# A change to a kernel

A Trainium2 kernel in raw Bass. Each change is traced through the code before it is run; then its result is given, and at the end why.

## The inputs

From the reference program:

~~~python
kernel_name = 'mk_decoder_postln_d2_seqx_r8_69ca25'
~~~

The reference program's inputs, by name, type and shape:

~~~text
x: float32 [4, 256, 256]
ctx_512: float32 [4, 256, 64]
L0_attn_w_q: float32 [256, 2048]
L0_attn_b_q: float32 [2048]
L0_attn_w_k: float32 [256, 2048]
L0_attn_b_k: float32 [2048]
L0_attn_w_v: float32 [256, 2048]
L0_attn_b_v: float32 [2048]
L0_attn_w_o: float32 [2048, 256]
L0_attn_b_o: float32 [256]
L0_xattn_Wq: float32 [64, 64]
L0_xattn_Wk: float32 [64, 64]
L0_xattn_gamma_raw: float32 []
L0_ffn_weight: float32 [256, 256]
L0_ffn_scale: float32 [256]
L0_ffn_expert_masks: float32 [32, 256, 256]
L0_ffn_router_w: float32 [32, 256]
L1_attn_Wq: float32 [256, 2048]
L1_attn_Wk: float32 [256, 512]
L1_attn_Wv: float32 [256, 512]
L1_attn_Wo: float32 [2048, 256]
L1_attn_head_scale: float32 [1, 16, 1, 1]
L1_xattn_W_k: float32 [64, 64]
L1_xattn_b_k: float32 [64]
L1_xattn_ln_gamma: float32 [256]
L1_xattn_ln_beta: float32 [256]
L1_ffn_w_router: float32 [256, 16]
L1_ffn_we1: float32 [16, 256, 128]
L1_ffn_we3: float32 [16, 256, 128]
L1_ffn_we2: float32 [16, 128, 256]
L1_ffn_ws1: float32 [256, 512]
L1_ffn_ws3: float32 [256, 512]
L1_ffn_ws2: float32 [512, 256]
~~~

## The kernel

This version passes the check below. Parts that the changes do not touch are left out, as marked.

~~~python
import concourse.bass as bass
from concourse import mybir
from contextlib import ExitStack
F32 = mybir.dt.float32
F32R = mybir.dt.float32r
BF16 = mybir.dt.bfloat16
ALU = mybir.AluOpType
ACT = mybir.ActivationFunctionType
AX = mybir.AxisListType
P = 128
B, T, D = 4, 256, 256
NT = B * T // P
KC = D // P
NTOK = B * T
HALF = NTOK // 2
BANK = 512
HEADS, DH = 16, 128
# ... lines 18 to 28 left out
class Count:
    def __init__(self, sem):
        self.sem, self.base, self.n = sem, 0, 0
    def inc(self, instruction):
        instruction.then_inc(self.sem, 1)
        self.n += 1
        return self.base + self.n
# ... lines 36 to 44 left out
def f32(ap):
    return ap.bitcast(F32)
class Chip:
    pass
def decoder(nc, a, out, upto=99):
    with ExitStack() as ctx:
        c = Chip()
        c.nc, c.a, c.out = nc, a, out
        c.sem = lambda name: ctx.enter_context(nc.semaphore(name))
        sb = lambda name, shape, dt=F32: ctx.enter_context(nc.sbuf_tensor(name, shape, dt))
        c.banks = [ctx.enter_context(nc.psum_tensor(f"bank{i}", [P, BANK], F32)) for i in range(8)]
        c.x = sb("x", [P, NT, D])
        c.xt_hi, c.xt_lo = sb("xt_hi", [P, KC, NTOK], F32R), sb("xt_lo", [P, KC, NTOK], F32R)
# ... lines 58 to 65 left out
        c.rt_hi, c.rt_lo = sb("rt_hi", [P, KC, EXPERTS0], F32R), sb("rt_lo", [P, KC, EXPERTS0], F32R)
        c.rows = sb("rows", [P, 5, D])
        c.ffn_weight, c.clipped, c.tern = sb("ffn_weight", [P, KC, D]), sb("clipped", [P, KC, D]), sb("tern", [P, KC, D], BF16)
        c.s_ffn_weight = c.sem("ffn_weight")
# ... lines 70 to 73 left out
        with AttentionWeights(c, 0) as weights:
            setup(c, weights)
            if upto >= 1:
                attention(c, 0, weights)
        with AttentionWeights(c, 1) as weights:
            if upto >= 2:
                graph_and_masked_experts(c, weights)
            if upto >= 5:
                attention(c, 1, weights)
# ... lines 83 to 86 left out
def dump(c):
    nc = c.nc
    s = c.sem("s_dump")
# ... lines 90 to 98 left out
LOW = slice(DC, 2 * DC)
def mm_stacked(nc, out, stacked, hi, lo, moving):
    for twice, start in ((hi, True), (lo, False)):
# ... lines 102 to 105 left out
def setup(c, weights):
    nc, a = c.nc, c.a
    with ExitStack() as ctx:
        sb = lambda name, shape, dt=F32: ctx.enter_context(nc.sbuf_tensor(name, shape, dt))
        ctx_nat = sb("ctx_nat", [P, NT, 2, DC])
        ctxt_hi, ctxt_lo = sb("ctxt_hi", [P, NTOK], F32R), sb("ctxt_lo", [P, NTOK], F32R)
        w_nat = sb("w_nat", [DC, 3, 2, DC])
        wt, qt = sb("wt", [P, 3, 2, DC], F32R), sb("qt", [P, NTOK], F32R)
        kt_hi, kt_lo = sb("kt_hi", [P, NTOK], F32R), sb("kt_lo", [P, NTOK], F32R)
        kv = sb("kv", [P, NT, P])
        bias_nat = sb("bias_nat", [3 * HEADS, DH])
        bk_col = sb("bk_col", [P, 1])
# ... lines 118 to 124 stand in the diff
        s_lo = c.sem("su_lo")
        bank = c.banks
        with nc.Block() as block:
# ... lines 128 to 134 stand in the diff
                sp.dma_start(r_nat[:], a["L0_ffn_router_w"]).then_inc(s_w, 16)
                for i, n in enumerate(("b_q", "b_k", "b_v")):
                    sp.dma_start(bias_nat[i * HEADS:(i + 1) * HEADS], a[f"L0_attn_{n}"].rearrange("(h d) -> h d", d=DH)).then_inc(s_w, 16)
                weights.first_loads(sp)
                sp.dma_start(causal_f[:], a["causal"]).then_inc(s_bias, 16)
                for i in range(2):
                    sp.dma_start(bk_col[i * DC:(i + 1) * DC], a["L1_xattn_b_k"].rearrange("(d o) -> d o", o=1)).then_inc(s_bias, 16)
                sp.dma_start(c.ffn_weight[:], a["L0_ffn_weight"].rearrange("(k p) i -> p k i", p=P)).then_inc(c.s_ffn_weight, 16)
                sp.dma_start(g_raw[:], a["L0_xattn_gamma_raw"].partition_broadcast(P)).then_inc(s_bias, 16)
                sp.dma_start(c.rows[:, ROW_BK, 0:DC], a["L1_xattn_b_k"].partition_broadcast(P)).then_inc(s_rows, 16)
                sp.dma_start(c.rows[:, ROW_BK, DC:P], a["L1_xattn_b_k"].partition_broadcast(P)).then_inc(s_rows, 16)
                for r, n in ((ROW_BO, "L0_attn_b_o"), (ROW_SCALE, "L0_ffn_scale"), (ROW_GAMMA, "L1_xattn_ln_gamma"), (ROW_BETA, "L1_xattn_ln_beta")):
                    sp.dma_start(c.rows[:, r], a[n].partition_broadcast(P)).then_inc(s_rows, 16)
# ... lines 148 to 156 stand in the diff
                pe.wait_ge(s_twice, 1)
                for h in range(2):
                    for t in range(4):
                        last = nc.tensor.transpose(bank[h][:, t * P:(t + 1) * P], ctx_nat[:, 4 * h + t].rearrange("p a d -> p (a d)"), c.ident[:])
                    last.then_inc(s_tr, 1)
                pe.wait_ge(s_twice, 2)
                for i in range(3):
                    nc.tensor.transpose(bank[2][:, i * DC:(i + 1) * DC], w_nat[:, i].rearrange("p a d -> p (a d)"), c.ident[0:DC, 0:DC])
                pe.wait_ge(s_w, 7 * 16)
                nc.tensor.transpose(bank[2][:, 192:192 + 3 * HEADS], bias_nat[:], c.ident[0:3 * HEADS, 0:3 * HEADS])
                for k in range(KC):
# ... lines 168 to 171 left out
                for i in range(3):
                    for h in range(2):
                        n = 2 * i + h
                        b = bank[(7, 0, 1, 2, 3, 4)[n]]
                        cols = slice(h * HALF, (h + 1) * HALF)
                        mm_stacked(nc, b[:], wt[:, i].rearrange("k a n -> k (a n)"), ctxt_hi[:, cols], ctxt_lo[:, cols], False).then_inc(s_tr, 1)
                for h in range(2):
                    for t in range(4):
                        cols = slice((4 * h + t) * P, (4 * h + t + 1) * P)
# ... lines 181 to 183 left out
                for b in range(B):
                    for h in range(2):
                        cols = slice(b * T + h * P, b * T + (h + 1) * P)
                        keys = slice(b * T, (b + 1) * T)
                        last = mm_stacked(nc, bank[(7, 0, 1, 2)[b]][:, h * T:(h + 1) * T], qt[:, cols], kt_hi[:, keys], kt_lo[:, keys], False)
                    last.then_inc(s_tr, 1)
            @block.scalar
            def _(act):
# ... lines 192 to 198 stand in the diff
                act.wait_ge(s_tr, 7)
                small = bank[2][:, 0:3 * DC].rearrange("k (i n) -> k i n", i=3)
                nc.scalar.activation(wt[:, :, 0], small, ACT.Copy)
                nc.scalar.activation(wt[:, :, 1], small, ACT.Copy)
                nc.scalar.activation(c.bias_t[:], bank[2][:, 192:192 + 3 * HEADS], ACT.Copy)
                hi.inc(nc.scalar.activation(c.rt_hi[:], bank[2][:, 256:256 + KC * EXPERTS0].rearrange("p (k e) -> p k e", k=KC), ACT.Copy))
                act.wait_ge(s_const, 16)
                nc.scalar.activation(c.ident_bf[:], c.ident[:], ACT.Copy)
                act.wait_ge(s_bias, 64)
                nc.scalar.activation(c.causal[:], causal_f[:], ACT.Copy)
                g = nc.scalar.activation(g_exp[:], g_raw[:], ACT.Exp, scale=-1.0)
                hi.inc(g)
                for i in range(3):
                    for h in range(2):
# ... lines 213 to 215 left out
                        dst = (qt, kt_hi, c.kvt_hi)[i][:, h * HALF:(h + 1) * HALF]
                        if i < 2:
                            hi.inc(nc.scalar.activation(dst, b[:], ACT.Copy))
                        else:
                            hi.inc(nc.scalar.activation(dst, b[:], ACT.Identity, bias=bk_col[:]))
                for h in range(2):
                    act.wait_ge(s_lo, 15 + h)
                    hi.inc(nc.scalar.activation(c.kv_hi[:, 4 * h:4 * h + 4], kv[:, 4 * h:4 * h + 4], ACT.Copy))
                for b in range(B):
                    act.wait_ge(s_tr, 16 + b)
                    src = bank[(7, 0, 1, 2)[b]][:].rearrange("p (h n) -> p h n", h=2)
                    nc.scalar.activation(c.sim[:, 2 * b:2 * b + 2], src, ACT.Copy, scale=1.0 / 16)
            @block.vector
            def _(dve):
                lo = Count(s_lo)
# ... lines 231 to 238 stand in the diff
                    lo.inc(nc.vector.tensor_tensor(ctxt_lo[:, cols], bank[h][:], f32(ctxt_hi[:, cols]), ALU.subtract))
                dve.wait_ge(s_hi, 7)
                small = bank[2][LOW, 0:3 * DC].rearrange("k (i n) -> k i n", i=3)
                nc.vector.tensor_tensor(wt[LOW, :, 0], small, f32(wt[LOW, :, 0]), ALU.subtract)
                lo.inc(nc.vector.tensor_tensor(wt[LOW, :, 1], small, f32(wt[LOW, :, 1]), ALU.subtract))
                lo.inc(nc.vector.tensor_tensor(c.rt_lo[:], bank[2][:, 256:256 + KC * EXPERTS0].rearrange("p (k e) -> p k e", k=KC),
                                               f32(c.rt_hi[:]), ALU.subtract))
                for i in range(3):
                    for h in range(2):
# ... lines 248 to 250 left out
                        cols = slice(h * HALF, (h + 1) * HALF)
                        if i == 0:
                            lo.inc(nc.vector.tensor_tensor(qt[LOW, cols], b[LOW], f32(qt[LOW, cols]), ALU.subtract))
                        elif i == 1:
                            lo.inc(nc.vector.tensor_tensor(kt_lo[:, cols], b[:], f32(kt_hi[:, cols]), ALU.subtract))
                        else:
                            lo.inc(nc.vector.scalar_tensor_tensor(c.kvt_lo[:, cols], b[:], bk_col[:], f32(c.kvt_hi[:, cols]), ALU.add, ALU.subtract))
                dve.wait_ge(s_rows, 6 * 16)
                for h in range(2):
                    dve.wait_ge(s_tr, 14 + h)
                    lo.inc(nc.vector.tensor_tensor(kv[:, 4 * h:4 * h + 4], bank[5 + h][:].rearrange("p (t n) -> p t n", t=4),
                                                   c.rows[:, ROW_BK, 0:P].unsqueeze(1).broadcast_to([P, 4, P]), ALU.add))
                for h in range(2):
                    dve.wait_ge(s_hi, 15 + h)
                    lo.inc(nc.vector.tensor_tensor(c.kv_lo[:, 4 * h:4 * h + 4], kv[:, 4 * h:4 * h + 4], f32(c.kv_hi[:, 4 * h:4 * h + 4]), ALU.subtract))
                dve.wait_ge(s_hi, 8)
                n = lo.inc(nc.vector.tensor_scalar(g_den[:], g_exp[:], 1.0, None, ALU.add))
                dve.wait_ge(s_lo, n)
                n = lo.inc(nc.vector.reciprocal(c.gamma[:], g_den[:]))
                dve.wait_ge(s_lo, n)
                lo.inc(nc.vector.tensor_scalar(c.one_less[:], c.gamma[:], -1.0, 2.0, ALU.mult, ALU.add))
                nc.vector.tensor_scalar(c.quarter[:], c.gamma[:], 0.25, None, ALU.mult)
            @block.gpsimd
            def _(pool):
                nc.gpsimd.memset(c.half_neg[:], -0.5)
                nc.gpsimd.memset(c.one[:], 1.0)
                pool.wait_ge(s_ctx, 16)
                nc.gpsimd.tensor_copy(ctx_nat[:, :, 1], ctx_nat[:, :, 0]).then_inc(s_twice, 1)
                pool.wait_ge(s_w, 7 * 16)
                nc.gpsimd.tensor_copy(w_nat[:, :, 1], w_nat[:, :, 0]).then_inc(s_twice, 1)
                pool.drain()
                weights.first_splits(pool)
class AttentionWeights:
    def __init__(self, c, layer):
        self.c, self.layer, self.rope = c, layer, layer == 1
        names = [f"L0_attn_w_{n}" for n in "qkvo"] if not self.rope else [f"L1_attn_W{n}" for n in "qkvo"]
        self.dram = {n: c.a[name].rearrange("(k p) n -> p k n", p=P) for n, name in zip("qkv", names)}
        self.dram["o"] = c.a[names[3]].rearrange("(h d) n -> d h n", d=DH)
        self.KVC = DH if self.rope else GROUP * DH
        self.KH = self.KVC // DH
        self.width = {"q": GROUP * DH, "k": self.KVC, "v": self.KVC, "o": GROUP}
    def __enter__(self):
        self.memory = ExitStack()
        sb = lambda name, shape, dt=F32: self.memory.enter_context(self.c.nc.sbuf_tensor(f"a{self.layer}_{name}", shape, dt))
        S = lambda name: self.c.sem(f"a{self.layer}_{name}")
        shape = {n: [P, KC, self.width[n]] for n in "qkv"} | {"o": [DH, GROUP, D]}
        self.raw = {n: sb(f"raw_{n}", shape[n]) for n in "qkvo"}
        self.hi = {n: sb(f"w{n}_hi", shape[n], F32R) for n in "qkvo"}
        self.lo = {n: sb(f"w{n}_lo", shape[n], F32R) for n in "qkvo"}
        self.s_raw = {n: S(f"raw_{n}") for n in "qkvo"}
        self.s_split_proj, self.s_split_v, self.s_split_o = S("split_proj"), S("split_v"), S("split_o")
        self.own = Count(S("pool"))
        if self.rope:
            self.cos, self.sin, self.scale_row = sb("cos", [P, T]), sb("sin", [P, T]), sb("scale_row", [P, HEADS])
            self.s_table = S("table")
# ... lines 306 to 309 left out
    def units(self, h):
        if self.rope and h % GROUP:
# ... lines 312 to 317 left out
    def first_loads(self, sp):
        for n in "kqvo":
            self.load(sp, n, 0)
        if self.rope:
# ... lines 322 to 325 left out
    def split(self, pool, parts, done):
        nc = self.c.nc
        for hi, lo, raw in parts:
            n = self.own.inc(nc.gpsimd.tensor_tensor(hi, raw, self.c.one[:].unsqueeze(1).broadcast_to(list(raw.shape)), ALU.mult))
        pool.wait_ge(self.own.sem, n)
        for hi, lo, raw in parts:
            last = nc.gpsimd.tensor_tensor(lo, raw, f32(hi), ALU.subtract)
        last.then_inc(done, 1)
    def split_proj(self, pool, g, h):
        parts = []
        for n, heads in (("k", self.KH), ("q", GROUP)):
            if (n, 0) in self.units(h):
                pool.wait_ge(self.s_raw[n], (g + h // GROUP) * 16 + 16)
                s = slice((h % heads) * DH, (h % heads + 1) * DH)
                parts.append((self.hi[n][:, :, s], self.lo[n][:, :, s], self.raw[n][:, :, s]))
        self.split(pool, parts, self.s_split_proj)
    def split_all(self, pool, n, g, done):
        pool.wait_ge(self.s_raw[n], g * 16 + 16)
        self.split(pool, [(self.hi[n][:], self.lo[n][:], self.raw[n][:])], done)
# ... lines 345 to 350 stand in the diff
    nc, a = c.nc, c.a
    rope = layer == 1
    KVC, KH, units = weights.KVC, weights.KH, weights.units
    s_raw, s_split_proj, s_split_v, s_split_o = weights.s_raw, weights.s_split_proj, weights.s_split_v, weights.s_split_o
    PROJ_TO = [sum(len(units(i)) for i in range(h)) for h in range(GROUP + 1)]
    PROJ = PROJ_TO[-1]
    VU = 2 if rope else NT
    OU = NT // 2
    RING = 3
# ... lines 360 to 365 left out
    first["v"], first["o"] = n, n + VU
    U = n + VU + OU
    assert U % RING == 0
    BEFORE = U - first["proj", GROUP]
    def number(g, step, u):
        return g * U + (BEFORE + first[step] + u)
    def ring_bank(step, u):
        return c.banks[5 + (BEFORE + first[step] + u) % RING]
    def taken(g, step, u):
        return number(g, step, u) + (RING + 1)
    with ExitStack() as ctx:
        sb = lambda name, shape, dt=F32: ctx.enter_context(nc.sbuf_tensor(f"a{layer}_{name}", shape, dt))
        queries, keys, vals = sb("queries", [DH, NTOK]), sb("keys", [DH, NTOK]), sb("vals", [P, NT, KVC])
# ... lines 379 to 384 left out
        if rope:
            cos, sin, scale_row, s_table = weights.cos, weights.sin, weights.scale_row, weights.s_table
            along, across = (sb(n, [P, 2, HALF]) for n in ("along", "across"))
        else:
            doubled = [weights.raw[n][:].rearrange("p k n -> p (k n)") for n in "qk"]
            similar = [c.sim[:, 4 * half:4 * half + 4].rearrange("p t n -> p (t n)") for half in range(2)]
            work = [sb(f"work{i}", [P, T]) for i in range(2)]
            top8 = sb("top8", [P, 8])
        S = lambda name: c.sem(f"a{layer}_{name}")
        s_proj, s_v, s_pv, s_o = S("proj"), S("v"), S("pv"), S("o")
# ... lines 395 to 400 stand in the diff
        s_pt, s_pt_free = S("pt"), S("pt_free")
        if not rope:
            s_tanh, s_kept, s_kept_t = S("tanh"), S("kept"), S("kept_t")
        s_residual = S("residual")
        s_dve = S("dve")
        def scores_bank(b, q):
            return (0, b * P, P) if q == 0 else (1 + b // 2, (b % 2) * T, T)
        def proj_index(g, h, u):
            return (g + h // GROUP) * PROJ + (PROJ_TO[h % GROUP] + u)
        with nc.Block() as block:
            @block.sync
            def _(sp):
                with sp.Fori(0, GROUPS - 1) as g:
                    sp.wait_ge(s_split_v, g + 1)
                    weights.load(sp, "v", g + 1)
                    sp.wait_ge(s_split_proj, g * GROUP + GROUP)
                    weights.load(sp, "q", g + 1)
                    weights.load(sp, "k", g + 1)
                    sp.wait_ge(s_split_o, g + 1)
                    weights.load(sp, "o", g + 1)
            @block.gpsimd
            def _(pool):
                pool.sem_inc(s_ot_lo, 2)
                def split_proj(g, h):
                    pool.wait_ge(s_proj, proj_index(g, h, len(units(h))))
                    weights.split_proj(pool, g, h)
                def split_v(g):
                    pool.wait_ge(s_v, g * VU + VU)
                    weights.split_all(pool, "v", g, s_split_v)
                def split_o(g):
                    pool.wait_ge(s_o, g * OU + OU)
                    weights.split_all(pool, "o", g, s_split_o)
                def rotate(g, h):
                    for u, (what, half) in enumerate(units(h) if rope else ()):
                        dst = (queries if what == "q" else keys)[:, half * HALF:(half + 1) * HALF]
                        pool.wait_ge(s_taken, taken(g, ("proj", h), u))
                        nc.gpsimd.tensor_tensor(dst, along[:, u % 2], across[:, u % 2], ALU.add).then_inc(s_rope, 1)
                def low(g, h):
                    for half in range(2):
                        pool.wait_ge(s_ot_hi, g * (2 * GROUP) + (2 * h + half + 1))
                        cols = slice(half * HALF, (half + 1) * HALF)
                        nc.gpsimd.tensor_tensor(ot_lo[:, h, cols], attended[:, cols], f32(ot_hi[:, h, cols]), ALU.subtract).then_inc(s_ot_lo, 1)
                def turn(g, more):
# ... lines 444 to 454 left out
                        split_proj(g, 5)
                        rotate(g, 4)
                    low(g, 2)
                    if more:
                        split_o(g)
                        rotate(g, 5)
# ... lines 461 to 466 stand in the diff
                    nc.gpsimd.tensor_tensor(c.x[:], c.x[:], c.rows[:, ROW_BO].unsqueeze(1).broadcast_to([P, NT, D]), ALU.add).then_inc(s_residual, 1)
                    pool.wait_ge(c.s_ffn_weight, 16)
                    nc.gpsimd.tensor_scalar(c.clipped[:], c.ffn_weight[:], 2.0, 1.0, ALU.mult, ALU.min)
                    pool.drain()
                    nc.gpsimd.tensor_scalar(c.ffn_weight[:], c.clipped[:], -1.0, 12582912.0, ALU.max, ALU.add)
                    pool.drain()
                    nc.gpsimd.tensor_scalar(c.tern[:], c.ffn_weight[:], -12582912.0, None, ALU.add)
                with pool.Fori(0, GROUPS - 1) as g:
                    weights.own.enter(g, GROUP + KH + 2)
                    turn(g, True)
                weights.own.leave(GROUPS - 1)
                turn(GROUPS - 1, False)
            @block.tensor
            def _(pe):
                pe.sem_inc(s_proj, PROJ)
                pe.sem_inc(s_v, VU)
                pe.sem_inc(s_o, OU)
                def claim(g, step, u):
                    pe.wait_ge(s_taken, number(g, step, u) + 1)
                    return ring_bank(step, u)
                def proj(g, h, part):
# ... lines 488 to 490 left out
                    for u in part:
                        what, half = units(h)[u]
                        bank = claim(g, ("proj", h), u)
                        hi, lo = weights.hi[what], weights.lo[what]
                        s = (h % (GROUP if what == "q" else KH)) * DH
                        cols = slice(half * HALF, (half + 1) * HALF)
                        for k in range(KC):
                            last = mm3(nc, bank[:], hi[:, k, s:s + DH], lo[:, k, s:s + DH], c.xt_hi[:, k, cols], c.xt_lo[:, k, cols], k == 0, k == KC - 1)
                        last.then_inc(s_proj, 1)
                def values(g):
                    pe.wait_ge(s_split_v, g + 2)
                    per = NT // VU
                    for u in range(VU):
                        bank = claim(g, "v", u)
                        for i in range(per):
                            t = u * per + i
                            cols = slice(t * P, (t + 1) * P)
                            for k in range(KC):
                                last = mm3(nc, bank[:, i * KVC:(i + 1) * KVC], c.xt_hi[:, k, cols], c.xt_lo[:, k, cols], weights.hi["v"][:, k], weights.lo["v"][:, k],
                                           k == 0, k == KC - 1)
                        last.then_inc(s_v, 1)
                def scores(g, h):
                    if rope:
                        pe.wait_ge(s_rope, proj_index(g, h, len(units(h))))
                    elif h > 1:
                        pe.wait_ge(s_taken, taken(g, ("proj", h), len(units(h)) - 1))
                    else:
                        pe.wait_ge(s_taken, taken(g, ("proj", GROUP + 1), len(units(h)) - 1) - U)
                    pe.wait_ge(s_exp, g * (GROUP * NT) + (h + 1) * NT)
                    for q in range(2):
                        for b in range(B):
                            i, at, width = scores_bank(b, q)
                            out = c.banks[i][:, at:at + width]
                            rows = slice(b * T + q * P, b * T + (q + 1) * P)
                            nc.tensor.matmul(out, queries[:, rows], keys[:, b * T:b * T + width], start=True, stop=False)
# ... lines 526 to 541 left out
                def pv(g, h):
                    if h == 0:
                        pe.wait_ge(s_taken, taken(g, "v", VU - 1) - U)
                    for half in range(2):
                        bank = claim(g, ("pv", h), half)
                        for i in range(2):
# ... lines 548 to 550 left out
                            s = slice((h % KH) * DH, (h % KH + 1) * DH)
                            out = bank[:, i * T:(i + 1) * T]
                            nc.tensor.matmul(out, vals[:, 2 * b, s], probs_t[:, at:at + T], start=True, stop=False)
                            last = nc.tensor.matmul(out[:, P:], vals[:, 2 * b + 1, s], probs_t[:, at + T:at + T + P], start=False, stop=True)
                        last.then_inc(s_pv, 1)
                def output(g):
                    pe.wait_ge(s_split_o, g + 1)
                    pe.wait_ge(s_ot_lo, g * (2 * GROUP) + (2 * GROUP + 2))
                    for u in range(OU):
                        bank = claim(g, "o", u)
                        for i in range(2):
                            cols = slice((2 * u + i) * P, (2 * u + i + 1) * P)
                            for h in range(GROUP):
                                last = mm3(nc, bank[:, i * D:(i + 1) * D], ot_hi[:, h, cols], ot_lo[:, h, cols], weights.hi["o"][:, h], weights.lo["o"][:, h],
                                           h == 0, h == GROUP - 1)
                        last.then_inc(s_o, 1)
                def last_output(g, units, heads):
# ... lines 568 to 572 left out
                    for u in units:
                        if 0 in heads:
                            nc.tensor.matmul(c.banks[u][:], c.ident_bf[:], c.zero[:].broadcast_to([P, BANK]), start=True, stop=False)
                        for i in range(2):
                            cols = slice((2 * u + i) * P, (2 * u + i + 1) * P)
                            for h in heads:
                                last = mm3(nc, c.banks[u][:, i * D:(i + 1) * D], ot_hi[:, h, cols], ot_lo[:, h, cols], weights.hi["o"][:, h], weights.lo["o"][:, h],
# ... lines 580 to 582 left out
                def kept_transposes(g):
                    pe.wait_ge(s_kept, 1)
                    pe.wait_ge(s_taken, taken(g, ("pv", GROUP - 1), 1))
# ... lines 586 to 590 left out
                def turn(g, more):
                    for h in range(1, GROUP + 1):
# ... lines 593 to 595 left out
                        early = 0 if rope or not count else count - 1
# ... lines 597 to 604 left out
                    if more:
                        values(g)
                        output(g)
                    else:
                        last_output(g, range(0, 3), range(2, 3))
                        if not rope:
# ... lines 611 to 616 left out
                values(-1)
# ... lines 618 to 621 left out
            def _(act):
                act.sem_inc(s_exp, NT)
                act.sem_inc(s_pt_free, 2)
                def exps(g, h):
                    for q in range(2):
                        for b in range(B):
# ... lines 628 to 631 left out
                            nc.scalar.activation(probs[h % 2][:, i, at:at + width], c.banks[i][:, at:at + width], ACT.Exp, bias=neg_peak[:, n:n + 1],
                                                 scale=SCALE, accum_out=row_sum[:, h % 2, n:n + 1]).then_inc(s_exp, 1)
                def pt(g, h):
                    for i in range(3):
                        act.wait_ge(s_pt, g * (3 * GROUP) + (3 * h + i + 1))
                        nc.scalar.activation(probs_t[:, i * BANK:(i + 1) * BANK], c.banks[3 + (3 * h + i) % 2][:], ACT.Copy).then_inc(s_pt_free, 1)
                def pv(g, h):
                    for half in range(2):
# ... lines 640 to 642 left out
                        act.sem_inc(s_seen, 1)
                        dst, src = attended[:, half * HALF:(half + 1) * HALF], ring_bank(("pv", h), half)[:]
                        if rope:
                            last = nc.scalar.activation(dst, src, ACT.Copy, scale=scale_row[:, bass.ds(g * GROUP + h, 1)])
                        else:
                            last = nc.scalar.activation(dst, src, ACT.Identity, bias=c.bias_t[:, bass.ds(g * GROUP + (h + 2 * HEADS), 1)])
                        last.then_inc(s_attended, 1)
                    for half in range(2):
                        act.wait_ge(s_attended, g * (2 * GROUP) + (2 * h + half + 1))
                        cols = slice(half * HALF, (half + 1) * HALF)
                        nc.scalar.activation(ot_hi[:, h, cols], attended[:, cols], ACT.Copy).then_inc(s_ot_hi, 1)
# ... lines 654 to 657 left out
                def turn(g, more):
                    for h in range(1, GROUP + 1):
                        if more or h < GROUP - 1:
                            exps(g, h)
                        pt(g, h - 1)
                        if not more and h == GROUP - 1:
                            exps(g, h)
                        pv(g, h - 1)
                        if not more and not rope and h == 1:
                            tanhs()
# ... lines 668 to 673 stand in the diff
            @block.vector
            def _(dve):
                own = Count(s_dve)
                dve.sem_inc(s_taken, RING)
                def proj(g, h, u):
                    n = proj_index(g, h, u)
                    what, half = units(h)[u]
                    cols = slice(half * HALF, (half + 1) * HALF)
                    bank = ring_bank(("proj", h), u)
                    dve.wait_ge(s_proj, n + (PROJ + 1))
                    if rope:
# ... lines 685 to 692 left out
                        last.then_inc(s_taken, 1)
                    else:
                        head = g * GROUP + (h + (0 if what == "q" else HEADS))
                        nc.vector.tensor_scalar((queries if what == "q" else keys)[:, cols], bank[:], c.bias_t[:, bass.ds(head, 1)], None,
                                                ALU.add).then_inc(s_taken, 1)
                def values(g, u):
                    per = NT // VU
                    dve.wait_ge(s_v, g * VU + (2 * VU + u + 1))
                    nc.vector.tensor_copy(vals[:, u * per:(u + 1) * per].rearrange("p t n -> p (t n)"), ring_bank("v", u)[:]).then_inc(s_taken, 1)
                def rows_of(i):
                    return (0, B) if i == 0 else (B + 2 * (i - 1), 2)
                def peaks(g, h):
                    for i in range(3):
                        dve.wait_ge(s_scores, g * (3 * GROUP) + (3 * h + i + 1))
                        n, rows = rows_of(i)
                        done = own.inc(nc.vector.tensor_reduce(peak[:, n:n + rows], c.banks[i][:].rearrange("p (r k) -> p r k", r=rows), AX.X, ALU.max))
                        dve.wait_ge(s_dve, done)
                        nc.vector.tensor_scalar(neg_peak[:, n:n + rows], peak[:, n:n + rows], -SCALE, None, ALU.mult).then_inc(s_peak, 1)
                def norm(g, h, i):
                    n, rows = rows_of(i)
                    dve.wait_ge(s_exp, g * (GROUP * NT) + ((h + 1) * NT + n + rows))
                    done = own.inc(nc.vector.reciprocal(row_inv[:, h % 2, n:n + rows], row_sum[:, h % 2, n:n + rows]))
                    dve.wait_ge(s_dve, done)
                    width = BANK // rows
                    for r in range(rows):
# ... lines 718 to 720 left out
                def pv(g, h):
                    dve.wait_ge(s_taken, number(g, ("pv", h), 0) + RING)
                    for half in range(2):
                        dve.wait_ge(s_attended, g * (2 * GROUP) + (2 * h + half + 1))
                        dve.sem_inc(s_taken, 1)
                def output(g, u, bank):
                    dve.wait_ge(s_o, g * OU + (OU + u + 1))
                    rows = c.x[:, 2 * u:2 * u + 2].rearrange("p t n -> p (t n)")
                    nc.vector.tensor_tensor(rows, rows, bank[:], ALU.add).then_inc(s_taken, 1)
                def skip(g, step, count):
                    dve.wait_ge(s_taken, number(g, step, 0) + RING)
                    dve.sem_inc(s_taken, count)
                ROUNDS = -(-KEEP // 8)
                def threshold(tile, begin, end):
                    if rope:
# ... lines 736 to 759 left out
                def symmetric():
                    for b in range(B):
                        dve.wait_ge(s_kept_t, b + 1)
                        rows = c.sim[:, 2 * b:2 * b + 2].rearrange("p t n -> p (t n)")
                        nc.vector.tensor_tensor(rows, rows, c.banks[4 + b][:], ALU.add)
                def turn(g, more):
                    for h in range(1, GROUP + 1):
# ... lines 767 to 782 left out
                        elif not rope:
                            keep([2 * g])
                        pv(g, h - 1)
                        if not more and not rope and h == 2:
                            keep([t for t in range(NT) if t != 2 * g])
                    if not more and not rope:
                        symmetric()
                    if more:
                        for u in range(VU):
                            values(g, u)
                            threshold(g * 2 + 1, u, u + 1)
                    for u in range(OU):
                        output(g, u, ring_bank("o", u) if more else c.banks[u])
                        if more:
                            threshold(g * 2 + 1, VU + u * 3, VU + u * 3 + 3)
                if rope:
                    dve.wait_ge(s_table, 48)
                for u in range(len(units(GROUP))):
                    proj(-1, GROUP, u)
                peaks(-1, GROUP)
                skip(-1, ("pv", GROUP - 2), 2)
                for u in range(len(units(GROUP + 1))):
                    proj(-1, GROUP + 1, u)
# ... lines 806 to 813 stand in the diff
                    norm(-1, GROUP, i)
                if not rope:
                    dve.wait_ge(s_residual, 1)
                per_turn = GROUP * 6
                with dve.Fori(0, GROUPS - 1) as g:
                    own.enter(g, per_turn)
                    turn(g, True)
                own.leave(GROUPS - 1)
                turn(GROUPS - 1, False)
class Norm:
    def __init__(self, c, name, sb):
# ... lines 825 to 827 left out
        self.s_var, self.s_rstd = c.sem(f"{name}_var"), c.sem(f"{name}_rstd")
# ... lines 829 to 835 left out
    def root(self, pool, half, eps=EPS, factor=None):
        part = slice(HALF_TILES[half].start, HALF_TILES[half].stop)
# ... lines 838 to 850 left out
    def apply(self, dve, half, s_done):
        self.wait(dve, half)
        for t in HALF_TILES[half]:
            x = self.c.x[:, t]
            self.nc.vector.tensor_scalar(x, x, self.mv[:, t, 0:1], self.rstd[:, t:t + 1], ALU.subtract, ALU.mult).then_inc(s_done, 1)
class Transposed:
    def __init__(self, c, name):
        self.c, self.nc = c, c.nc
        self.s_tr, self.s_hi, self.s_lo = (c.sem(f"{name}_{n}") for n in ("tr", "hi", "lo"))
        self.order = [(h, k) for h in range(2) for k in range(KC)]
# ... lines 861 to 866 left out
    def act(self, act):
        for n, (h, k) in enumerate(self.order):
            act.wait_ge(self.s_tr, n + 1)
            self.nc.scalar.activation(self.c.xt_hi[:, k, h * HALF:(h + 1) * HALF], self.c.banks[4 + n][:], ACT.Copy).then_inc(self.s_hi, 1)
    def dve(self, dve):
        for n, (h, k) in enumerate(self.order):
            dve.wait_ge(self.s_hi, n + 1)
            cols = slice(h * HALF, (h + 1) * HALF)
            self.nc.vector.tensor_tensor(self.c.xt_lo[:, k, cols], self.c.banks[4 + n][:], f32(self.c.xt_hi[:, k, cols]), ALU.subtract).then_inc(self.s_lo, 1)
    def wait(self, pe, half=1):
        pe.wait_ge(self.s_lo, KC * (half + 1))
def route(c, out, w_hi, w_lo, experts):
    for t in range(NT):
        cols = slice(t * P, (t + 1) * P)
        for k in range(KC):
            last = mm3(c.nc, out[:, t * experts:(t + 1) * experts], c.xt_hi[:, k, cols], c.xt_lo[:, k, cols], w_hi[:, k], w_lo[:, k], k == 0, k == KC - 1)
    return last
def graph_and_masked_experts(c, weights):
    nc, a = c.nc, c.a
    PAIRS = EXPERTS0 // 2
    RING = 4
    with ExitStack() as ctx:
        sb = lambda name, shape, dt=F32: ctx.enter_context(nc.sbuf_tensor(f"b_{name}", shape, dt))
# ... lines 890 to 895 left out
        raw = [sb(f"raw{i}", [P, 2, KC, D]) for i in range(2)]
        masked = [sb(f"masked{i}", [P, 2, KC, D], BF16) for i in range(2)]
        w = [sb(f"w{i}", [P, KC, 2 * D], F32R) for i in range(2)]
        acc = [sb(f"acc{i}", [P, NT, D]) for i in range(2)]
        S = lambda name: c.sem(f"b_{name}")
        s_numbers, s_raw = S("numbers"), [S(f"raw{i}") for i in range(2)]
        s_norm2, s_norm3, s_sum = S("norm2"), S("norm3"), S("sum")
        s_logits, s_above, s_likely, s_acc0 = S("logits"), S("above"), S("likely"), S("acc0")
        s_masked, s_turned, s_w = S("masked"), S("turned"), S("w")
        s_out, s_used = S("out"), S("used")
        def summed(engine, queue, half):
            part = slice(HALF_TILES[half].start, HALF_TILES[half].stop)
            engine.tensor_tensor(acc[0][:, part], acc[0][:, part], acc[1][:, part], ALU.add)
            queue.drain()
            wide = c.rows[:, ROW_SCALE].unsqueeze(1).broadcast_to([P, NT // 2, D])
            return engine.tensor_tensor(acc[0][:, part], acc[0][:, part], wide, ALU.mult)
        with nc.Block() as block:
            @block.sync
            def _(sp):
                sp.dma_start(numbers[:], a["numbers"]).then_inc(s_numbers, 16)
                weights.first_loads(sp)
# ... lines 917 to 925 left out
            def _(pool):
                pool.sem_inc(s_masked, 2)
# ... lines 928 to 932 left out
                def mask(i, j):
                    pair = i * 2 + j
                    pool.wait_ge(s_raw[j], i * 32 + 32)
                    pool.wait_ge(s_turned, pair + 1)
                    wide = c.tern[:].unsqueeze(1).broadcast_to([P, 2, KC, D])
                    nc.gpsimd.tensor_tensor(masked[j][:], raw[j][:], wide, ALU.mult).then_inc(s_masked, 1)
                with pool.Fori(0, PAIRS // 2) as i:
# ... lines 940 to 945 stand in the diff
            @block.tensor
            def _(pe):
                pe.sem_inc(s_turned, 2)
                pe.sem_inc(s_out, 2 * NT)
                turned2.pe(pe, s_norm2, 4)
                turned2.wait(pe)
                route(c, c.banks[0], c.rt_hi, c.rt_lo, EXPERTS0).then_inc(s_logits, 1)
                def turn(i, j):
                    pair = i * 2 + j
                    pe.wait_ge(s_masked, pair + 3)
                    pe.wait_ge(s_w, pair + 1)
                    bank = c.banks[6 + j][:].bitcast(BF16)
                    for k in range(KC):
                        for e in range(2):
                            for o in range(KC):
# ... lines 961 to 963 left out
                def products(i, j):
                    pair = i * 2 + j
                    pe.wait_ge(s_w, pair + 3)
                    for t in range(NT):
                        pe.wait_ge(s_used, i * (2 * NT) + (j * NT + t + 1))
                        out = c.banks[t % RING][:]
                        cols = slice(t * P, (t + 1) * P)
                        for k in range(KC):
                            nc.tensor.matmul(out, c.xt_hi[:, k, cols], w[j][:, k], start=k == 0, stop=False)
                            last = nc.tensor.matmul(out, c.xt_lo[:, k, cols], w[j][:, k], start=False, stop=k == KC - 1)
# ... lines 974 to 987 left out
            def _(act):
                act.sem_inc(s_w, 2)
# ... lines 990 to 992 left out
                def weights(i, j):
# ... lines 994 to 996 left out
                    nc.scalar.activation(w[j][:].rearrange("p k n -> p (k n)"), c.banks[6 + j][:].bitcast(BF16), ACT.Copy).then_inc(s_w, 1)
                with act.Fori(0, PAIRS // 2) as i:
                    weights(i, 0)
                    weights(i, 1)
                turned3.act(act)
            @block.vector
            def _(dve):
                dve.sem_inc(s_used, RING)
                rows = lambda t: c.x[:, t]
                for half in range(2):
                    norm1.moments(dve, rows, half)
                for half in range(2):
# ... lines 1009 to 1012 left out
                    norm2.moments(dve, rows, half)
# ... lines 1014 to 1021 left out
                nc.vector.tensor_tensor(above[:], logits, wide(top), ALU.subtract).then_inc(s_above, 1)
# ... lines 1023 to 1042 left out
                def add(i, j):
                    for t in range(NT):
                        dve.wait_ge(s_out, i * (2 * NT) + (2 * NT + j * NT + t + 1))
                        for e in range(2):
                            g = flat[:, bass.ds(i * 4 + (t * EXPERTS0 + 2 * j + e), 1)]
                            last = nc.vector.scalar_tensor_tensor(acc[e][:, t], c.banks[t % RING][:, e * D:(e + 1) * D], g, acc[e][:, t], ALU.mult, ALU.add)
# ... lines 1049 to 1054 left out
                for half in range(2):
                    part = slice(HALF_TILES[half].start, HALF_TILES[half].stop)
# ... lines 1057 to 1062 left out
                    norm3.moments(dve, rows, half)
# ... lines 1064 to 1066 left out
def cross_and_experts(c):
# ... lines 1068 to 1070 left out
    with ExitStack() as ctx:
        sb = lambda name, shape, dt=F32: ctx.enter_context(nc.sbuf_tensor(f"d_{name}", shape, dt))
# ... lines 1073 to 1077 left out
        wr, wr_hi, wr_lo = sb("wr", [P, KC, EXPERTS1]), sb("wr_hi", [P, KC, EXPERTS1], F32R), sb("wr_lo", [P, KC, EXPERTS1], F32R)
# ... lines 1079 to 1084 left out
        w_hi, w_lo = ([sb(f"w_{n}{i}", [P, 3, D], F32R) for i in range(2)] for n in ("hi", "lo"))
        silu, act_full = sb("silu", [P, 2, HALF]), [sb(f"h{i}", [HID, NTOK]) for i in range(2)]
        h_hi, h_lo = ([sb(f"h_{n}{i}", [HID, NTOK], F32R) for i in range(2)] for n in ("hi", "lo"))
        S = lambda name: c.sem(f"d_{name}")
        s_wr, s_wr_hi, s_wr_lo = S("wr"), S("wr_hi"), S("wr_lo")
        s_norm4, s_ot, s_ot_hi, s_ot_lo = S("norm4"), S("ot"), S("ot_hi"), S("ot_lo")
        s_sim, s_peak, s_exp, s_norm5 = S("sim"), S("peak"), S("exp"), S("norm5")
        s_scored = S("scored")
        s_logits, s_above, s_likely = S("logits"), S("above"), S("likely")
        s_raw_up, s_raw_down = ([S(f"raw_{n}{i}") for i in range(2)] for n in ("up", "down"))
        s_split_up, s_split_down, s_pool = S("split_up"), S("split_down"), S("pool")
        s_up, s_silu, s_h, s_h_hi, s_h_lo = S("up"), S("silu"), S("h"), S("h_hi"), S("h_lo")
        s_out, s_used, s_norm6, s_store = S("out"), S("used"), S("norm6"), S("store")
        with nc.Block() as block:
            @block.sync
            def _(sp):
                sp.dma_start(wr[:], a["L1_ffn_w_router"].rearrange("(k p) e -> p k e", p=P)).then_inc(s_wr, 16)
                def load(j, done, first, third, second):
                    sp.wait_ge(s_split_up, done)
                    sp.dma_start(raw[j][:, 0].rearrange("p (k n) -> p k n", k=KC), first).then_inc(s_raw_up[j], 16)
                    sp.dma_start(raw[j][:, 1].rearrange("p (k n) -> p k n", k=KC), third).then_inc(s_raw_up[j], 16)
# ... lines 1106 to 1112 left out
                for e in range(EXPERTS1, PIECES):
                    cols = slice((e - EXPERTS1) * HID, (e - EXPERTS1 + 1) * HID)
# ... lines 1115 to 1120 left out
            def _(pool):
                own = Count(s_pool)
                pool.sem_inc(s_split_up, 2)
                pool.sem_inc(s_split_down, 2)
# ... lines 1125 to 1128 left out
                def split(j, part, done):
                    width = part.stop - part.start
                    n = own.inc(nc.gpsimd.tensor_tensor(w_hi[j][:, part], raw[j][:, part], c.one[:].unsqueeze(1).broadcast_to([P, width, D]), ALU.mult))
                    pool.wait_ge(s_pool, n)
                    nc.gpsimd.tensor_tensor(w_lo[j][:, part], raw[j][:, part], f32(w_hi[j][:, part]), ALU.subtract).then_inc(done, 1)
                def split_up(i, j):
                    pool.wait_ge(s_raw_up[j], i * 32 + 32)
                    pool.wait_ge(s_up, i * 8 + (4 * j + 4))
                    split(j, slice(0, 2), s_split_up)
                def split_down(i, j):
                    pool.wait_ge(s_raw_down[j], i * 16 + 16)
                    pool.wait_ge(s_out, i * (2 * OUT) + (j + 1) * OUT)
                    split(j, slice(2, 3), s_split_down)
                def low(i, j):
                    for half in range(2):
                        pool.wait_ge(s_h_hi, i * 4 + (2 * j + half + 1))
                        cols = slice(half * HALF, (half + 1) * HALF)
                        nc.gpsimd.tensor_tensor(h_lo[j][:, cols], act_full[j][:, cols], f32(h_hi[j][:, cols]), ALU.subtract).then_inc(s_h_lo, 1)
# ... lines 1147 to 1162 left out
            def _(pe):
                pe.sem_inc(s_out, 2 * OUT)
                pe.sem_inc(s_up, 8)
                turned4.pe(pe, s_norm4, 4)
                for b in range(B):
                    turned4.wait(pe, b // 2)
                    rows = slice(b * T, (b + 1) * T)
                    for k in range(KC):
                        last = mm3(nc, c.banks[b // 2][:, (b % 2) * T:(b % 2 + 1) * T], c.kv_hi[:, 2 * b + k], c.kv_lo[:, 2 * b + k],
                                   c.xt_hi[:, k, rows], c.xt_lo[:, k, rows], k == 0, k == KC - 1)
                    if b % 2:
                        last.then_inc(s_ot, 1)
                for b in range(B):
# ... lines 1176 to 1180 left out
                    for i in range(2):
                        rows = slice(b * T + i * P, b * T + (i + 1) * P)
# ... lines 1183 to 1221 left out
            def _(act):
                act.wait_ge(s_wr, 16)
                nc.scalar.activation(wr_hi[:], wr[:], ACT.Copy).then_inc(s_wr_hi, 1)
                turned4.act(act)
                for h in range(2):
                    act.wait_ge(s_ot, h + 1)
                    nc.scalar.activation(ot[:, h * HALF:(h + 1) * HALF], c.banks[h][:], ACT.Copy).then_inc(s_ot_hi, 1)
                for t in range(NT):
                    act.wait_ge(s_peak, t // 4 + 1)
                    nc.scalar.activation(probs[:, t], scores[:, t], ACT.Exp, bias=peak[:, t:t + 1], accum_out=row_sum[:, t:t + 1]).then_inc(s_exp, 1)
# ... lines 1232 to 1234 left out
                def hidden(i, j):
                    for half in range(2):
# ... lines 1237 to 1241 left out
                        nc.scalar.activation(h_hi[j][:, cols], act_full[j][:, cols], ACT.Copy).then_inc(s_h_hi, 1)
# ... lines 1243 to 1247 left out
            def _(dve):
                dve.sem_inc(s_h, 2)
                dve.sem_inc(s_used, OUT)
                rows = lambda t: c.x[:, t]
# ... lines 1252 to 1254 left out
                nc.vector.tensor_tensor(wr_lo[:], wr[:], f32(wr_hi[:]), ALU.subtract).then_inc(s_wr_lo, 1)
# ... lines 1256 to 1258 left out
                for h in range(2):
                    dve.wait_ge(s_ot_hi, h + 1)
                    cols = slice(h * HALF, (h + 1) * HALF)
                    nc.vector.tensor_tensor(ot[LOW, cols], c.banks[h][LOW], f32(ot[LOW, cols]), ALU.subtract).then_inc(s_ot_lo, 1)
# ... lines 1263 to 1299 left out
                nc.vector.tensor_tensor(above[:], logits[:], wide(best[:, :, 0:1]), ALU.subtract).then_inc(s_above, 1)
# ... lines 1301 to 1381 left out
~~~

## The check

Each version is built for the chip and then run in the instruction-level simulator with its race detector on. The run must end, and the outputs must be finite and agree with the reference within bounds. A version can fail by a data race, a semaphore race, a deadlock, NaN or inf, wrong values, a read of memory that it has not written, or a refusal by the build. The simulator fills memory that was never written with NaN and refuses most reads of bytes that still belong to an earlier tile. The race detector takes semaphore waits and drains, with what follows from them, as order. Queue order serves between TensorE's matmuls and transposes, except in the row-tile case below; on another engine it does not order a compute instruction's write after an earlier compute instruction's read, whatever the distance. It also counts as data races, when nothing orders them, two engines on one PSUM bank and 32-partition quadrant, reads included; two matmuls from different row tiles of one tiling mode into one bank and quadrant; and two Pool instructions in which different Q7 cores both read or both write the same 16 partitions, the cores being counted from each operand's start partition. A wait on an engine's compute instruction covers its earlier compute instructions. Most reads of SBUF or PSUM bytes last written under another tensor's name are refused, padding included.

## Change 1, to the kernel above

~~~diff
--- before.py
+++ after.py
@@ -118,7 +118,8 @@
         r_nat = sb("r_nat", [EXPERTS0, D])
         causal_f = sb("causal_f", [P, P])
         g_raw, g_exp, g_den = sb("g_raw", [P, 1]), sb("g_exp", [P, 1]), sb("g_den", [P, 1])
-        s_x, s_ctx, s_w, s_const, s_bias, s_rows = (c.sem(f"su_{n}") for n in ("x", "ctx", "w", "const", "bias", "rows"))
+        s_x = [c.sem(f"su_x{h}") for h in range(2)]
+        s_ctx, s_w, s_const, s_bias, s_rows = (c.sem(f"su_{n}") for n in ("ctx", "w", "const", "bias", "rows"))
         s_twice = c.sem("su_twice")
         s_tr = c.sem("su_tr")
         s_hi = c.sem("su_hi")
@@ -128,7 +129,8 @@
             @block.sync
             def _(sp):
                 sp.dma_start(c.ident[:], a["ident"]).then_inc(s_const, 16)
-                sp.dma_start(c.x[:], a["x"].rearrange("b (t p) d -> p (b t) d", p=P)).then_inc(s_x, 16)
+                for h in range(2):
+                    sp.dma_start(c.x[:, 4 * h:4 * h + 4], a["x"][2 * h:2 * h + 2].rearrange("b (t p) d -> p (b t) d", p=P)).then_inc(s_x[h], 16)
                 sp.dma_start(ctx_nat[:, :, 0], a["ctx_512"].rearrange("b (t p) d -> p (b t) d", p=P)).then_inc(s_ctx, 16)
                 for i, n in enumerate(("L0_xattn_Wq", "L0_xattn_Wk", "L1_xattn_W_k")):
                     sp.dma_start(w_nat[:, i, 0], a[n]).then_inc(s_w, 16)
@@ -148,9 +150,9 @@
             @block.tensor
             def _(pe):
                 pe.wait_ge(s_const, 16)
-                pe.wait_ge(s_x, 16)
-                for k in range(KC):
-                    for h in range(2):
+                for h in range(2):
+                    pe.wait_ge(s_x[h], 16)
+                    for k in range(KC):
                         for t in range(4):
                             last = nc.tensor.transpose(bank[3 + 2 * k + h][:, t * P:(t + 1) * P], c.x[:, 4 * h + t, k * P:(k + 1) * P], c.ident[:])
                         last.then_inc(s_tr, 1)
@@ -192,7 +194,8 @@
                 hi = Count(s_hi)
                 for n in range(4):
                     act.wait_ge(s_tr, 1 + n)
-                    hi.inc(nc.scalar.activation(c.xt_hi[:, n // 2, (n % 2) * HALF:(n % 2 + 1) * HALF], bank[3 + n][:], ACT.Copy))
+                    k, h = n % 2, n // 2
+                    hi.inc(nc.scalar.activation(c.xt_hi[:, k, h * HALF:(h + 1) * HALF], bank[3 + 2 * k + h][:], ACT.Copy))
                 for h in range(2):
                     act.wait_ge(s_tr, h + 5)
                     hi.inc(nc.scalar.activation(ctxt_hi[:, h * HALF:(h + 1) * HALF], bank[h][:], ACT.Copy))
@@ -231,8 +234,9 @@
                 nc.vector.memset(c.zero[:], 0.0)
                 for n in range(4):
                     dve.wait_ge(s_hi, 1 + n)
-                    cols = slice((n % 2) * HALF, (n % 2 + 1) * HALF)
-                    lo.inc(nc.vector.tensor_tensor(c.xt_lo[:, n // 2, cols], bank[3 + n][:], f32(c.xt_hi[:, n // 2, cols]), ALU.subtract))
+                    k, h = n % 2, n // 2
+                    cols = slice(h * HALF, (h + 1) * HALF)
+                    lo.inc(nc.vector.tensor_tensor(c.xt_lo[:, k, cols], bank[3 + 2 * k + h][:], f32(c.xt_hi[:, k, cols]), ALU.subtract))
                 for h in range(2):
                     dve.wait_ge(s_hi, h + 5)
                     cols = slice(h * HALF, (h + 1) * HALF)
@@ -345,6 +349,7 @@
     def first_splits(self, pool):
         for h in range(GROUP, GROUP + 2):
             self.split_proj(pool, -1, h)
+    def second_splits(self, pool):
         self.split_all(pool, "v", 0, self.s_split_v)
         self.split_proj(pool, -1, GROUP + 2)
 def attention(c, layer, weights):
@@ -395,6 +400,7 @@
         s_taken = S("taken")
         s_attended = S("attended")
         s_ot_hi, s_ot_lo = S("ot_hi"), S("ot_lo")
+        s_vals = S("vals")
         s_seen = S("seen")
         s_rope = S("rope")
         s_scores, s_peak, s_exp, s_norm = S("scores"), S("peak"), S("exp"), S("norm")
@@ -461,6 +467,8 @@
                     low(g, 3)
                     if more:
                         split_proj(g, 6)
+                if not rope:
+                    weights.second_splits(pool)
                 rotate(-1, 4)
                 rotate(-1, 5)
                 if not rope:
@@ -668,6 +676,9 @@
                 if rope:
                     act.wait_ge(s_table, 48)
                 exps(-1, GROUP)
+                for u in range(VU):
+                    act.wait_ge(s_v, VU + u + 1)
+                    nc.scalar.activation(vals[:, u * NT // VU:(u + 1) * NT // VU].rearrange("p t n -> p (t n)"), ring_bank("v", u)[:], ACT.Copy).then_inc(s_vals, 1)
                 with act.Fori(0, GROUPS - 1) as g:
                     turn(g, True)
                 turn(GROUPS - 1, False)
@@ -806,8 +817,10 @@
                     threshold(NT - 1, 2 * u, 2 * u + 2)
                 skip(-1, ("pv", GROUP - 1), 2)
                 search = 2 * GROUP
+                dve.wait_ge(s_taken, number(-1, "v", 0) + RING)
                 for u in range(VU):
-                    values(-1, u)
+                    dve.wait_ge(s_vals, u + 1)
+                    dve.sem_inc(s_taken, 1)
                     threshold(NT - 1, search + 3 * u // 2, search + 3 * (u + 1) // 2)
                 skip(-1, "o", OU)
                 for i in range(3):
@@ -940,6 +953,7 @@
                     mask(i, 0)
                     mask(i, 1)
                 weights.first_splits(pool)
+                weights.second_splits(pool)
                 pool.wait_ge(s_used, RING + (PAIRS - 1) * NT + NT // 2)
                 summed(nc.gpsimd, pool, 0).then_inc(s_sum, 1)
                 norm3.roots(pool)
~~~

### Trace

1. Hunks, in order.
- Setup semaphores: `s_x` becomes a list of two, `su_x0` and `su_x1`.
- SP: the load of `c.x` becomes two DMAs, tiles 0-3 and tiles 4-7.
- PE: the transpose loops are exchanged, h outside and k inside, with a wait on `s_x[h]`. Banks 3 to 6, `s_tr` 1 to 4.
- ACT and DVE: `k, h = n % 2, n // 2`, bank `3 + 2 * k + h`, into `xt_hi` and `xt_lo`.
- `first_splits` is cut in two. `second_splits` holds the v split and the projection split for GROUP + 2.
- `attention`: new semaphore `s_vals`. Pool calls `second_splits` when not rope.
- ACT: VU copies from ring banks 5-7 into `vals`, each raising `s_vals`.
- DVE: `values(-1, u)` becomes a wait on `s_vals` and a `sem_inc(s_taken, 1)`.
- Graph block: `second_splits` follows `first_splits`.

2. The x load. `a["x"][2 * h:2 * h + 2]` has two batches of two tiles, so `p (b t) d` gives four tiles for `c.x[:, 4 * h:4 * h + 4]`. For h=1, batch 2 tile 0 lands in tile 4, as `(b t)` over all four batches gave. Each DMA has its own semaphore and 16 is its full count; the Trainium skill's DMA page says only the full 16 means that all data landed, and warns against sharing one semaphore between DMAs in flight. PE reads `c.x[:, 4 * h + t]` after `pe.wait_ge(s_x[h], 16)`, so the half still arriving is disjoint from the half being read. Closed.

3. Transposes against their consumers. PE order is now (h,k) = (0,0), (0,1), (1,0), (1,1), in banks 3, 5, 4, 6, with `s_tr` = 1, 2, 3, 4. ACT n=1 has k=1, h=0, bank 5 after `s_tr` 2; n=2 has k=0, h=1, bank 4 after 3; n=3 has bank 6 after 4. DVE uses the same formula after `s_hi` = n+1, and subtracts the same `xt_hi` slice. While DVE reads bank 3, ACT reads bank 5. Four increments remain on each counter, so the later `h + 5`, 7 and 15 do not move.

4. Is a bank overwritten too early because bank 4 is now drained third rather than second? `mm_stacked` writes bank 3 at n=4 and bank 4 at n=5. The wait in front of it is left out. The matmuls read `wt[LOW]`, whose subtract is the seventh `s_lo` increment (4 + 2 + 1), on the same DVE queue as the four `xt_lo` subtracts. Any wait that covers `wt` covers all four bank reads, whatever their order. The bank 5 and 6 matmuls come later still on PE.

5. Pool splits for layer 0. Setup does h=GROUP and GROUP+1. In attention, Pool then runs `split_all(pool, "v", 0, ...)` and `split_proj(pool, -1, GROUP + 2)` before its Fori. The program order of splits is unchanged, so `own.n` and the values of `s_split_proj` (3) and `s_split_v` (1) at loop entry are unchanged. `weights.own` and the raw/hi/lo tensors belong to `weights`, which stays open over both calls; `c.one` was written in setup's block.

6. Does anything use these bytes before the later split? PE's `values(-1)` waits `s_split_v` for g+2 = 1, which is now a real wait. SP at g=0 waits `s_split_v` 1 before reloading raw v, and `s_split_proj` for GROUP before reloading raw q and k, so the late reads are covered. PE's wait in `proj` (lines 488-490) is left out; in later turns the splits and projections share that block, so the same code must already order them. The new q slice is for head 2, and the prologue's h=GROUP and GROUP+1 use heads 0 and 1. `doubled` aliases raw q and k; its use is in left-out lines, but SP reloads those buffers through the Fori, so a use before the last turn would already clash.

7. Could Pool hang there? `second_splits` waits only `s_raw["v"]` and `s_raw["q"]`, at 16 from DMAs issued in setup, and its own semaphore. Nothing in attention precedes it except `pool.sem_inc(s_ot_lo, 2)`. For layer 1 the graph block calls both parts back to back, the old sequence.

8. ACT copies. Layer 0: VU = NT = 8, KVC = 512; u=0 copies tile 0, u=4 tile 4, u=7 tile 7, each 512 columns, one bank. Layer 1: VU = 2, KVC = 128; `u*NT//VU` gives 0:4 and 4:8, again 512 columns. The wait `VU + u + 1` equals the old `g * VU + (2 * VU + u + 1)` at g=-1. ACT may read fp32 PSUM and write fp32 SBUF.

9. The ring count. `skip(-1, ("pv", GROUP - 1), 2)` leaves `s_taken` at `number(-1, "v", 0) + RING`, which the new DVE wait names, so no engine-attached increment is outstanding when the sequencer increments begin. For u=0 DVE waits `s_vals` 1 then adds 1; at u=7 the total is number + RING + 8, exactly what `skip(-1, "o", OU)` waits for. The thresholds between do not touch `s_taken` in any printed line.

10. Data order through it. PE claiming unit v3 waits `number + 1`, that is v0's increment, which DVE issues only after `s_vals` 1, after ACT's read of that bank. PE's first `pv(0, 0)` waits `taken(0, "v", VU - 1) - U`, all VU increments, hence all ACT writes of `vals`. DVE's own later `values(0, u)` overwrites `vals` after DVE waited for the last `s_vals`, and `s_v` orders it after PE's reads. ACT reads ring banks 5-7 only between PE's `s_v` and the freeing increment, so no bank is shared.

11. Could ACT, DVE and PE wait in a ring? ACT reaches the copies after `exps(-1, GROUP)`, which needs `peaks(-1, GROUP)`, and DVE runs that before the v waits. PE's scores for that step must precede `values(-1)`, since DVE already needed them before taking the units ahead of v. `norm(-1, GROUP, i)` follows on DVE and needs `s_exp`, already raised. `exps` cannot need that norm, because the norm needs it. No cycle.

12. Names. Semaphore `a0_vals` equals tensor name `a0_vals`. The code already has `b_raw0` as both tensor and semaphore, and `ffn_weight` too, so the two kinds do not collide. No SBUF or PSUM is added.

13. Weighing. No fault was found. The riskiest new access is ACT's read of a ring bank followed by PE's next claim of it; `dve.wait_ge(s_vals, u + 1)` before `dve.sem_inc(s_taken, 1)` closes it. What remains is left-out waits in PE's `proj` and setup. The forecast is a pass.

Verdict before the run: it passes the check (chance of passing: 87 in 100).

### Result

The version passed the check.

## Why change 1 passed

A near version failed with a semaphore race:

~~~text
SemaphoreRace: PE (I-82) waits for semaphore $109 su_x >= 16, which can be met by SP (I-53) (incremented it to 16) and also by SP (I-54) (incremented it to 32): on hardware the wait may pass after either.
~~~

From that version to this one:

~~~diff
--- before.py
+++ after.py
@@ -119,5 +119,6 @@
         causal_f = sb("causal_f", [P, P])
         g_raw, g_exp, g_den = sb("g_raw", [P, 1]), sb("g_exp", [P, 1]), sb("g_den", [P, 1])
-        s_x, s_ctx, s_w, s_const, s_bias, s_rows = (c.sem(f"su_{n}") for n in ("x", "ctx", "w", "const", "bias", "rows"))
+        s_x = [c.sem(f"su_x{h}") for h in range(2)]
+        s_ctx, s_w, s_const, s_bias, s_rows = (c.sem(f"su_{n}") for n in ("ctx", "w", "const", "bias", "rows"))
         s_twice = c.sem("su_twice")
         s_tr = c.sem("su_tr")
@@ -130,5 +131,5 @@
                 sp.dma_start(c.ident[:], a["ident"]).then_inc(s_const, 16)
                 for h in range(2):
-                    sp.dma_start(c.x[:, 4 * h:4 * h + 4], a["x"][2 * h:2 * h + 2].rearrange("b (t p) d -> p (b t) d", p=P)).then_inc(s_x, 16)
+                    sp.dma_start(c.x[:, 4 * h:4 * h + 4], a["x"][2 * h:2 * h + 2].rearrange("b (t p) d -> p (b t) d", p=P)).then_inc(s_x[h], 16)
                 sp.dma_start(ctx_nat[:, :, 0], a["ctx_512"].rearrange("b (t p) d -> p (b t) d", p=P)).then_inc(s_ctx, 16)
                 for i, n in enumerate(("L0_xattn_Wq", "L0_xattn_Wk", "L1_xattn_W_k")):
@@ -151,5 +152,5 @@
                 pe.wait_ge(s_const, 16)
                 for h in range(2):
-                    pe.wait_ge(s_x, 16 * h + 16)
+                    pe.wait_ge(s_x[h], 16)
                     for k in range(KC):
                         for t in range(4):
~~~

The load of `c.x` now runs as two DMAs on the SP queue, both in flight together, while PE starts on tiles 0-3 before tiles 4-7 have landed. That is where it could most easily have broken. Giving each half its own counter, `.then_inc(s_x[h], 16)` matched by `pe.wait_ge(s_x[h], 16)`, keeps it right: only one DMA can raise each semaphore, so 16 means that this half is complete.

The near version differs in exactly these lines. Both DMAs incremented one `su_x`, and PE waited for `16 * h + 16`. The message names the pair: SP (I-53) took the semaphore to 16 and SP (I-54) to 32, and PE (I-82), waiting for 16, could be met by either. The rule comes from the message and from the Trainium skill's DMA page: engine completions of a later DMA can fill the count of an earlier one, so a DMA that is waited for alone while another is in flight, with nothing ordering the later one behind it, needs its own semaphore. On a chip PE could then transpose tiles that are still arriving; not run.

The other new handover holds too: DVE does `dve.wait_ge(s_vals, u + 1)` before `dve.sem_inc(s_taken, 1)`, so PE reclaims a ring bank only after ACT has read it.

The trace in hindsight. Step 2 decided the point that the near version got wrong: it gave each half its own semaphore as the reason and named the hazard of sharing one. Steps 9 and 10 close the `s_taken` handover, and their counts hold: three ring slots plus eight units for layer 0.

Step 7 is false in one detail: in layer 0 `KH` equals `GROUP`, and `weights.own.enter(g, GROUP + KH + 2)` counts a k split for every head, so `split_proj(pool, -1, GROUP + 2)` also waits for `s_raw["k"]` at 16 and splits the k slice of head 2, which step 6 leaves out. That wait is met by a DMA issued in setup and already waited for in `first_splits`, so the conclusion of step 7 stands.

Steps 4 and 6 rested on left-out lines: the wait in front of `mm_stacked`, PE's wait in `proj`, and the use of `doubled`. Step 11 also leaned on unprinted lines of `scores` and `exps`. The pass settles these doubts for the simulator only.

To carry over. When one DMA is split into several so that a consumer can start on the first part, check that each part that is waited for alone while another is in flight, with nothing ordering the two, raises its own semaphore; a threshold below the total on a shared one does not then identify which part has landed.
